# A change to a kernel

A Trainium2 kernel in raw Bass. Each change is traced through the code before it is run; then its result is given, and at the end why.

## The inputs

From the reference program:

~~~python
kernel_name = 'mk_vit_tower_cls_d1_tok_img1024_r4_6bd7bc'
~~~

The reference program's inputs, by name, type and shape:

~~~text
x: float32 [8, 5, 128, 128]
cls_tok: float32 [1, 1, 256]
L0_tok_W: float32 [320, 256]
L0_tok_gamma: float32 [256]
L0_attn_w_qkv: float32 [768, 256]
L0_attn_w_out: float32 [256, 256]
L0_attn_b_out: float32 [256]
L0_ffn_gamma: float32 [256]
L0_ffn_beta: float32 [256]
L0_ffn_router_w: float32 [8, 256]
L0_ffn_W1: float32 [8, 256, 1024]
L0_ffn_W2: float32 [8, 1024, 256]
~~~

## The kernel

This version passes the check below. Parts that the changes do not touch are left out, as marked.

~~~python
from contextlib import ExitStack
import concourse.bass as bass
import numpy as np
from concourse import mybir
F32 = mybir.dt.float32
BF16 = mybir.dt.bfloat16
I32 = mybir.dt.int32
ALU = mybir.AluOpType
ACT = mybir.ActivationFunctionType
AX = mybir.AxisListType
P = 128
B, C, IMG = 8, 5, 128
PATCH = 8
GRID = IMG // PATCH
D = 256
NP_ = GRID * GRID
NTOK = NP_ + 1
ROWS = B * NTOK
HEADS, HD = 16, 16
E, F = 8, 1024
KC = D // P
NFEAT = C * PATCH * PATCH
FC = 64
FPART = [P, P, NFEAT - 2 * P]
BANK = 512
TILES = 2 * B
EPS = 1e-5
TEMP = 1.5
SLOTS = (2 * ROWS + E * (P - 1)) // P
# ... lines 30 to 37 stand in the diff
T_QM = T_KM + 32
T_HM = T_QM + 32
# ... lines 40 to 42 left out
def shape_tables():
# ... lines 44 to 48 left out
    cos = np.cos(ang)[lane % (HD // 2)].astype(np.float32)
    sign = np.where(lane < HD // 2, -1.0, 1.0).astype(np.float32)
    sin = (np.sin(ang)[lane % (HD // 2)] * sign[:, None]).astype(np.float32)
    eye = np.eye(P, dtype=np.float32)
# ... lines 53 to 71 stand in the diff
        tab[:, T_ROW + n] = -1.0 * (p % 32 == HD * (1 - n))
    tab[p, T_KM + 4 * ab + r] = 1
# ... lines 74 to 83 left out
    def __init__(self, eng, sem, apart=None):
        self.eng, self.sem, self.n, self.turn, self.apart = eng, sem, 0, 0, apart
    def done(self, ins, apart=None):
        ins.then_inc(self.sem, 1)
        self.n += 1
        wait(self.eng, self.sem, self.turn + self.n, apart or self.apart)
# ... lines 90 to 94 left out
def wait(eng, sem, value, apart=None):
# ... lines 96 to 99 left out
def vit_block(nc, x, cls_tok, tok_w, tok_gamma, w_qkv, w_out, b_out, f_gamma, f_beta, router_w, w1, w2,
# ... lines 101 to 103 left out
    def at(name, shape, dt, offset):
        return nc.alloc_sbuf_tensor_at(name, shape, dt, offset=offset)
    def size(shape, dt):
        n = 1
        for s in shape[1:]:
            n *= s
        return (n * (2 if dt == BF16 else 4) + 31) // 32 * 32
    class Region:
        def __init__(self, start):
            self.end = start
        def add(self, name, shape, dt=F32):
            t = at(name, shape, dt, self.end)
            self.end += size(shape, dt)
            return t
    with ctx:
        keep = Region(base[0])
        eye = keep.add("eye", [P, P])
        trib = keep.add("trib", [P, P], BF16)
        onesb = keep.add("onesb", [P, P], BF16)
        tab = keep.add("tab", [P, T_END])
# ... lines 124 to 128 left out
        lwt = keep.add("lwt", [P, SLOTS])
        gid = keep.add("gid", [P, SLOTS], I32)
        sid = keep.add("sid", [P, SLOTS], I32)
        eid = keep.add("eid", [1, SLOTS], I32)
        lgt = keep.add("lgt", [P, 17, E])
# ... lines 134 to 136 left out
        lo = Region(keep.end)
# ... lines 138 to 146 left out
        h = lo.add("h", [P, 4, 2, D])
        h1 = lo.add("h1", [P, 2, 2, D])
        xn = lo.add("xn", [P, 2, 2, D])
        xnt = lo.add("xnt", [P, KC, 2 * P])
# ... lines 151 to 157 stand in the diff
        rec = lo.add("rec", [P, NP_ // 32])
# ... lines 159 to 168 stand in the diff
        vblk = hi.add("vblk", [P, HEADS, 32])
        vcr = hi.add("vcr", [P, D])
        cqk = hi.add("cqk", [P, 4])
# ... lines 172 to 231 stand in the diff
        w1c = fx.add("w1c", [P, 2, KC, F])
        ht = fx.add("ht", [P, 2, F // P, P])
        yb = fx.add("yb", [P, 2, D])
        W_EXPERT = KC * F * 4
        w_start = nc.sbuf_usable_end // 64 * 64 - 2 * E * W_EXPERT
        wr = Region(w_start)
        w1_sb = wr.add("w1_sb", [P, E, KC, F])
        w2_sb = wr.add("w2_sb", [P, E, F // P, D])
# ... lines 240 to 245 stand in the diff
        m_ps = [ctx.enter_context(nc.psum_tensor(f"m_ps{n}", [P, BANK], F32)) for n in range(2)]
        bank = [s_ps[:, 0:BANK], s_ps[:, BANK:], st_ps[:, 0:BANK], st_ps[:, BANK:],
                o_ps[0][:, :], o_ps[1][:, :], m_ps[0][:, :], m_ps[1][:, :]]
        xn_rows = nc.dram_tensor("xn_rows", [ROWS, D], F32).ap()
        def sem(name):
            return ctx.enter_context(nc.semaphore(name))
        pool_passed = sem("pool_passed")
        x_in = [sem(f"x_in{n}") for n in range(3)]
# ... lines 254 to 260 stand in the diff
        wt_centred = sem("wt_centred")
        x_turned0, xt_dve, xt_act = sem("x_turned0"), sem("xt_dve"), sem("xt_act")
        setup_ready, setup_act, setup_dve = sem("setup_ready"), sem("setup_act"), sem("setup_dve")
        cls_stats, zc_turned, cls_norm, zc_ready, ztc_ready = sem("cls_stats"), sem("zc_turned"), sem("cls_norm"), sem("zc_ready"), sem("ztc_ready")
        cls_proj, cls_set = sem("cls_proj"), sem("cls_set")
        m_full = [sem("m_full0"), sem("m_full1")]
        m_free = [sem("m_free0"), sem("m_free1")]
        u_stats, g_ready, g_stats, tok_norm, z_ready, h_ready = (
            sem("u_stats"), sem("g_ready"), sem("g_stats"), sem("tok_norm"), sem("z_ready"), sem("h_ready"))
        qr_ready, kr_ready, qm_ready, km_ready = sem("qr_ready"), sem("kr_ready"), sem("qm_ready"), sem("km_ready")
        scq_in = [sem("scq_in0"), sem("scq_in1")]
        s_full, s_max, d_ready, pck_ready = sem("s_full"), sem("s_max"), sem("d_ready"), sem("pck_ready")
        mrow_in = [sem("mrow_in0"), sem("mrow_in1")]
        st_full, exp_done, pv_done, o_turned, oc_ready = (
            sem("st_full"), sem("exp_done"), sem("pv_done"), sem("o_turned"), sem("oc_ready"))
        h1_stats, post_norm, u2_ready, base_ready, xn_ready = (
            sem("h1_stats"), sem("post_norm"), sem("u2_ready"), sem("base_ready"), sem("xn_ready"))
        xn_out, base_out = [sem("xn_out0"), sem("xn_out1")], [sem("base_out0"), sem("base_out1")]
        tail_out = sem("tail_out")
# ... lines 280 to 288 stand in the diff
            sem("g2_ready"), sem("y_ready"), sem("y_added"))
# ... lines 290 to 299 stand in the diff
            i, s = divmod(k, 8)
            uses = []
# ... lines 302 to 333 left out
        def taken(eng, *use):
            _, _, free, n = m_of(*use)
            eng.wait_ge(free, n + 1)
# ... lines 337 to 363 left out
        def _(sp):
# ... lines 365 to 395 left out
            def store_xn(i):
                sp.wait_ge(xn_ready, i + 1)
                dst = xn_rows[i * NP_:(i + 1) * NP_, :].rearrange("(t p) d -> p t d", t=2)
                sp.dma_start(dst, xn[:, i % 2, :, :]).then_inc(xn_out[i % 2], 16)
            for k in range(LAST):
# ... lines 401 to 403 left out
                if s == 0 and has(i):
# ... lines 405 to 410 stand in the diff
                if i == B and s == 7:
# ... lines 412 to 418 stand in the diff
            sp.dma_start(out[ROWS:ROWS + P, :], h1[:, (B - 1) % 2, 0, :]).then_inc(tail_out, 16)
            sp.wait_ge(cxn_ready, 1)
            sp.dma_start(xn_rows[B * NP_:ROWS, :], xnc[:, :]).then_inc(tail_out, 16)
            sp.wait_ge(tail_out, 16 * 3)
            for n in range(2):
                sp.wait_ge(base_out[n], 16 * B // 2)
            sp.wait_ge(y_added, 16 * SLOTS)
        @block.gpsimd
        def _(pool):
# ... lines 428 to 508 left out
            for k in range(LAST):
# ... lines 510 to 527 left out
                if i == B and s == 7:
# ... lines 529 to 541 stand in the diff
                pool.wait_ge(xn_out[n], 16 * B // 2)
# ... lines 543 to 570 left out
        def _(act):
# ... lines 572 to 622 left out
            def mask_k(j):
                act.wait_ge(kr_ready, j + 1)
                for ab in range(2):
                    act.activation(km[:, j % 2, ab, :, :], kr[:, j % 2, :, :], ACT.Identity,
                                   bias=tab[:, T_ROW + ab:T_ROW + ab + 1],
                                   scale=tab[:, T_MASK + ab:T_MASK + ab + 1]).then_inc(km_ready, 1)
            def exp_scores(n):
                act.wait_ge(st_full, n + 1)
                act.activation(pt[:, n % 4, :, :, :].rearrange("p r t q -> p (r t q)"), st_ps[:, :], ACT.Exp,
                               scale=1.0 / HD ** 0.5).then_inc(exp_done, 1)
            def exp_cls(i, c):
# ... lines 634 to 639 stand in the diff
                for t in range(2):
                    act.activation(xn[:, i % 2, t, :], h1[:, i % 2, t, :], ACT.Identity, bias=rp[:, i % 2, 3, t:t + 1],
                                   scale=rp[:, i % 2, 2, t:t + 1]).then_inc(u2_ready, 1)
            def make_base(i):
                for t in range(2):
                    act.activation(h1[:, i % 2, t, :], h1[:, i % 2, t, :], ACT.Identity, bias=rp[:, i % 2, 5, t:t + 1],
                                   scale=rp[:, i % 2, 4, t:t + 1]).then_inc(base_ready, 1)
# ... lines 647 to 663 left out
            for k in range(LAST):
# ... lines 665 to 669 left out
                if s == 7 and has(i + 1):
# ... lines 671 to 676 stand in the diff
                    make_base(i - 3)
# ... lines 678 to 706 left out
                if i == B and s == 6:
                    act.wait_ge(c_post, 1)
                    act.activation(xnc[:, :], h1c[:, :], ACT.Identity, bias=rp[0:B, 2, 3, 0:1],
                                   scale=rp[0:B, 2, 2, 0:1]).then_inc(cu2_ready, 1)
                    act.activation(h1c[:, :], h1c[:, :], ACT.Identity, bias=rp[0:B, 2, 5, 0:1],
                                   scale=rp[0:B, 2, 4, 0:1]).then_inc(cbase_ready, 1)
                if i == B + 1 and s == 1:
# ... lines 714 to 721 stand in the diff
                act.activation(xgt[:, par, :, :], bank[4][:, 0:D].rearrange("p (k q) -> p k q", k=KC),
                               ACT.Copy).then_inc(xgt_ready, 1)
            def silu(t, par):
                wait(act, g2_ready, t - 1)
                for half in range(2):
                    wait(act, g1_ready, 2 * t + half + 1)
                    act.activation(ht[:, par, half * 4:half * 4 + 4, :],
                                   bank[2 * par + half].rearrange("p (c q) -> p c q", c=4), ACT.Silu).then_inc(silu_done, 1)
# ... lines 730 to 736 left out
        def _(dve):
# ... lines 738 to 851 left out
            def set_cls():
# ... lines 853 to 855 left out
                for c in range(KC):
                    dve.tensor_scalar(kcb[:, c, :], tab[:, T_KM:T_KM + 32], cqk[:, 2 + c:3 + c], None, ALU.mult)
                    step.done(dve.tensor_scalar(qcb[:, c, :], tab[:, T_QM:T_QM + 32], cqk[:, c:c + 1], None, ALU.mult))
                    dve.tensor_copy(q128[:, c, :, 8 * c:8 * c + 8],
                                    qcb[:, c, 0:8].unsqueeze(1).to_broadcast([P, B, 8])).then_inc(cls_set, 1)
                hm = tab[0:CR, T_HM:T_HM + HEADS].unsqueeze(2).to_broadcast([CR, HEADS, HD])
                dve.tensor_tensor(out=vblk[0:CR, :, 0:HD], in0=bank[5][0:CR, 0:D].rearrange("p (h i) -> p h i", i=HD),
                                  in1=hm, op=ALU.mult).then_inc(cls_set, 1)
                dve.tensor_copy(vblk[0:CR, :, HD:32], hm).then_inc(cls_set, 1)
                dve.tensor_copy(vcr[0:1, :], bank[5][0:1, 0:D]).then_inc(cls_set, 1)
# ... lines 866 to 871 stand in the diff
            set_cls()
            stats_u(1)
            stats_g(1)
            rotate(0, "q", 0, qr, qr_ready)
# ... lines 876 to 878 left out
            for k in range(LAST):
# ... lines 880 to 910 left out
                if s == 6:
                    if has(i - 2):
                        stats_h1(i - 2)
                    if has(i - 3):
# ... lines 915 to 920 stand in the diff
                    dve.wait_ge(cls_set, CLS_SETS)
                    step.done(dve.tensor_reduce(out=scol[:, 0:1], in_=scq[:, :], op=ALU.max, axis=AX.X))
# ... lines 923 to 934 left out
                if i == B and s == 4:
# ... lines 936 to 939 left out
                    taken(dve, "c_op")
                    moments(3, [h1c[:, :]], mv[:, 3, 1], ch_stats)
                if i == B + 1 and s == 3:
# ... lines 943 to 1037 stand in the diff
                for k in range(KC):
                    dve.tensor_copy(w1c[:, par, k, :], w1_sb[:, e, k, :]).then_inc(w1_ready, 1)
            def scale_y(t, par):
# ... lines 1041 to 1055 stand in the diff
        @block.tensor
        def _(pe):
            def mm(out_, lhs, rhs, start, stop):
                return pe.matmul(out_, lhs, rhs, start=start, stop=stop)
# ... lines 1060 to 1184 left out
            def out_project(i):
                m, full = use_bank("op", i)
                pe.wait_ge(oc_ready, 2 * i + 2)
                for t in range(2):
# ... lines 1189 to 1194 stand in the diff
                for t in range(2):
                    for kk in range(KC):
                        c0 = kk * NP_ + t * P
                        last = pe.transpose(m[:, c0:c0 + P], xn[:, i % 2, t, kk * P:(kk + 1) * P], eye[:, :])
# ... lines 1199 to 1242 left out
            for k in range(LAST):
# ... lines 1244 to 1252 left out
                        project(i + 1, "q")
                if s == 1 and has(i + 2):
# ... lines 1255 to 1260 stand in the diff
                    if has(i):
                        turn_max(i, 0)
# ... lines 1263 to 1314 left out
                if i == B + 1 and s == 2:
                    m, full = use_bank("c_lg")
                    taken(pe, "c_xnt")
# ... lines 1318 to 1335 stand in the diff
                for k in range(KC):
                    last = pe.transpose(bank[4][:, k * P:(k + 1) * P], xg[:, par, k * P:(k + 1) * P], eye[:, :])
                last.then_inc(x_turned, 1)
            def gemm1(t, par):
                wait(pe, xgt_ready, t + 1)
                wait(pe, w1_ready, KC * (t + 1))
                for half in range(2):
                    wait(pe, silu_done, 2 * t - 3 + half)
# ... lines 1344 to 1349 left out
            def gemm2(t, par, e):
                wait(pe, y_ready, t - 1)
                for c in range(F // P):
                    if c % 4 == 0:
                        wait(pe, silu_done, 2 * t + c // 4 + 1)
                    last = mm(bank[5 + par][:, 0:D], ht[:, par, c, :], w2_sb[:, e, c, :], c == 0, c == F // P - 1)
# ... lines 1356 to 1364 stand in the diff
            def tile(t, par, more):
                e_before = expert(t - 1)
                gemm1(t, par)
                if more:
                    turn_g(t + 1, 1 - par)
                gemm2(t - 1, 1 - par, e_before)
# ... lines 1371 to 1388 left out
~~~

## The check

Each version is built for the chip and then run in the instruction-level simulator with its race detector on. The run must end, and the outputs must be finite and agree with the reference within bounds. A version can fail by a data race, a semaphore race, a deadlock, NaN or inf, wrong values, a read of memory that it has not written, or a refusal by the build. The simulator fills memory that was never written with NaN and refuses most reads of bytes that still belong to an earlier tile. The race detector takes semaphore waits and drains, with what follows from them, as order. Queue order serves between TensorE's matmuls and transposes, except in the row-tile case below; on another engine it does not order a compute instruction's write after an earlier compute instruction's read, whatever the distance. It also counts as data races, when nothing orders them, two engines on one PSUM bank and 32-partition quadrant, reads included; two matmuls from different row tiles of one tiling mode into one bank and quadrant; and two Pool instructions in which different Q7 cores both read or both write the same 16 partitions, the cores being counted from each operand's start partition. A wait on an engine's compute instruction covers its earlier compute instructions. Most reads of SBUF or PSUM bytes last written under another tensor's name are refused, padding included.

## Change 1, to the kernel above

~~~diff
--- before.py
+++ after.py
@@ -30,8 +30,9 @@
 CLS = B
 CR = 64
 LAG = 7
-T_DUMMY, T_IDHI, T_IDLO, T_VALID, T_INV, T_DESC, T_J128, T_I128, T_I40, T_RESET = (
-    0, 1, 18, 35, 52, 69, 77, 94, 222, 262)
+GROUPS = ((0, 14), (14, 17))
+T_DUMMY, T_P, T_FIRST, T_VALID, T_INV, T_DESC, T_J128, T_I128, T_I40, T_RESET = (
+    0, 1, 2, 36, 53, 54, 62, 79, 207, 247)
 T_MASK = T_RESET + E * 17
 T_ROW = T_MASK + 2
 T_KM = T_ROW + 2
@@ -53,19 +54,18 @@
     tri = np.triu(np.ones((P, P), np.float32), 1)
     tab = np.zeros((P, T_END), np.float32)
     tab[:, T_DUMMY] = ROWS + p - 1
-    tab[:, T_IDHI:T_IDHI + TILES] = np.arange(TILES) // 2
-    tab[:, T_IDLO:T_IDLO + TILES] = p[:, None] + np.arange(TILES) % 2 * P
-    tab[:, T_IDHI + TILES] = B
-    tab[:, T_IDLO + TILES] = p
+    tab[:, T_P] = p
+    tab[:, T_FIRST:T_FIRST + 34] = np.tile(np.arange(1, 18) * P, 2)
     valid = np.ones((P, 17), np.float32)
     valid[B:, 16] = 0
     tab[:, T_VALID:T_VALID + 17] = valid
-    tab[:, T_INV:T_INV + 17] = (1 - valid) * 8192
+    tab[B:, T_INV] = 8192
     tab[:, T_DESC:T_DESC + E] = E - np.arange(E)
     tab[:, T_J128:T_J128 + 17] = np.arange(17) * P
     tab[:, T_I128:T_I128 + P] = np.arange(P)
     tab[:, T_I40:T_I40 + SLOTS] = np.arange(SLOTS)
-    tab[:, T_RESET:T_RESET + E * 17] = np.tile(np.arange(17) != 0, E)
+    for t0, t1 in GROUPS:
+        tab[:, T_RESET + E * t0:T_RESET + E * t1] = np.tile(np.arange(t1 - t0) != 0, E)
     r, ab = p // 32, p // HD % 2
     for n in range(2):
         tab[:, T_MASK + n] = ab == n
@@ -151,7 +151,6 @@
         h1c = lo.add("h1c", [B, D])
         xnc = lo.add("xnc", [B, D])
         xntc = lo.add("xntc", [P, KC, B])
-        oc_at = lo.end
         oc = lo.add("oc", [P, 2, KC, NP_])
         oq = lo.add("oq", [P, 2, NP_])
         ot = lo.add("ot", [P, NP_])
@@ -159,10 +158,20 @@
         xin = at("xin", [P, C, PATCH, GRID, PATCH], F32, x_at)
         assert x_at + size([P, NFEAT * GRID], F32) <= lo.end
         hi = Region(lo.end)
+        turned = hi.add("turned", [P, 2, KC, NP_])
+        zt = hi.add("zt", [P, KC, NP_])
+        z = hi.add("z", [P, 2, D])
+        g = hi.add("g", [P, 2, 2, D])
+        qr = hi.add("qr", [P, 2, KC, NP_])
+        kr = hi.add("kr", [P, 2, KC, NP_])
+        xs = at("xs", [P, GRID, NFEAT], F32, lo.end)
+        assert lo.end + size([P, NFEAT * GRID], F32) <= hi.end
+        wqkv_t = hi.add("wqkv_t", [P, KC, 3 * D])
+        cos = hi.add("cos", [P, NP_])
+        sin = hi.add("sin", [P, NP_])
+        gam_t = hi.add("gam_t", [P, D])
         pt = hi.add("pt", [P, 4, 2, 2, NP_])
         km = hi.add("km", [P, 2, 2, KC, NP_])
-        xs = at("xs", [P, GRID, NFEAT], F32, lo.end)
-        assert lo.end + size([P, NFEAT * GRID], F32) <= hi.end
         scls = hi.add("scls", [P, 2, NP_])
         mrow = hi.add("mrow", [CR, 2, NP_])
         pck = hi.add("pck", [P, 2, 2, NP_])
@@ -172,60 +181,54 @@
         kcb = hi.add("kcb", [P, KC, 32])
         qcb = hi.add("qcb", [P, KC, 32])
         q128 = hi.add("q128", [P, KC, B, HEADS])
-        zc = hi.add("zc", [CR, D])
-        ztc = hi.add("ztc", [P, KC, CR])
         mx = hi.add("mx", [P, 2, 2, 64])
-        wqkv_t = hi.add("wqkv_t", [P, KC, 3 * D])
-        cos = hi.add("cos", [P, NP_])
-        sin = hi.add("sin", [P, NP_])
-        gam_t = hi.add("gam_t", [P, D])
-        wt = hi.add("wt", [P, 3, D])
-        wmean = hi.add("wmean", [P, 3])
-        usb = hi.add("usb", [P, 2, D])
-        g = hi.add("g", [P, 2, 2, D])
-        z = hi.add("z", [P, 2, D])
-        zt = hi.add("zt", [P, KC, NP_])
-        turned = hi.add("turned", [P, 2, KC, NP_])
-        qr = hi.add("qr", [P, 2, KC, NP_])
-        kr = hi.add("kr", [P, 2, KC, NP_])
         qm = hi.add("qm", [P, 3, 2, KC, NP_])
         vv = hi.add("vv", [P, B, 2, HEADS, 32])
-        xt = hi.add("xt", [P, 3, B, NP_])
-        wq_raw = hi.add("wq_raw", [P, 6, D])
-        wo_in = hi.add("wo_in", [P, KC, D])
-        r_raw = hi.add("r_raw", [E, D])
-        tri_f = hi.add("tri_f", [P, P])
         scq = hi.add("scq", [P, NTOK])
         pcq = hi.add("pcq", [P, NTOK])
         ptc = hi.add("ptc", [P, 2, B, 32])
         ptk = hi.add("ptk", [P, B, 32])
         om = hi.add("om", [P, 2, D])
         scol = hi.add("scol", [P, 4])
-        ro = Region(oc_at)
-        sel = [ro.add(f"sel{k}", [P, 17, E]) for k in range(2)]
+        spent = hi.end
+        zc = hi.add("zc", [CR, D])
+        ztc = hi.add("ztc", [P, KC, CR])
+        wmean = hi.add("wmean", [P, 3])
+        wt = hi.add("wt", [P, 3, D])
+        usb = hi.add("usb", [P, 2, D])
+        xt = hi.add("xt", [P, 3, B, NP_])
+        wq_raw = hi.add("wq_raw", [P, 6, D])
+        wo_in = hi.add("wo_in", [P, KC, D])
+        r_raw = hi.add("r_raw", [E, D])
+        tri_f = hi.add("tri_f", [P, P])
+        ro = Region(lo.end)
+        sel = ro.add("sel", [P, 2, 17, E])
         prob = ro.add("prob", [P, 17, E])
-        tmp8 = ro.add("tmp8", [P, 17, E])
-        col = [ro.add(f"col{k}", [P, 17]) for k in range(3)]
+        tmp8 = ro.add("tmp8", [P, 2, 17, E])
+        col = [ro.add(f"col{k}", [P, 17]) for k in range(2)]
         topw = ro.add("topw", [P, 2, 17])
         mask = ro.add("mask", [P, 17, E], BF16)
-        tot = ro.add("tot", [P, E, 17])
-        cum = ro.add("cum", [P, E, 17])
+        tot = [ro.add(f"tot{n}", [P, E, t1 - t0]) for n, (t0, t1) in enumerate(GROUPS)]
+        cum = [ro.add(f"cum{n}", [P, E, t1 - t0]) for n, (t0, t1) in enumerate(GROUPS)]
         posn = ro.add("posn", [P, 17, E])
-        ntl = ro.add("ntl", [P, 3, E])
+        ntl = ro.add("ntl", [P, 4, E])
         big17 = ro.add("big17", [P, E, 17])
-        pos2 = ro.add("pos2", [P, 2, 17])
-        posi = ro.add("posi", [P, 2, 17], I32)
+        rank = ro.add("rank", [P, 2, 17])
+        rnki = ro.add("rnki", [P, 2, 17], I32)
         poa = ro.add("poa", [P, 2, 17], I32)
         pop = ro.add("pop", [P, 2, 17], I32)
-        poaf = ro.add("poaf", [P, 34])
-        popf = ro.add("popf", [P, 34])
+        poaf = ro.add("poaf", [P, 2, 17])
+        popf = ro.add("popf", [P, 2, 17])
+        slot = ro.add("slot", [P, 2, 17])
         wres = ro.add("wres", [P, 34])
         wpart = ro.add("wpart", [P, 3, 34], BF16)
-        vals = ro.add("vals", [P, 34, 6, SLOTS], BF16)
-        lst = ro.add("lst", [P, 7, SLOTS])
+        ohp = ro.add("ohp", [P, 34, P], BF16)
+        ones = ro.add("ones", [P, 34, SLOTS], BF16)
+        vals = ro.add("vals", [P, 34, 5, SLOTS], BF16)
+        lst = ro.add("lst", [P, 5, SLOTS])
+        idx = ro.add("idx", [P, 2, SLOTS], I32)
         ecmp = ro.add("ecmp", [1, SLOTS, E])
         esum = ro.add("esum", [1, SLOTS])
-        ohp = ro.add("ohp", [P, 34, P], BF16)
         fx = Region(keep.end)
         xg = fx.add("xg", [P, 2, D])
         xgt = fx.add("xgt", [P, 2, KC, P])
@@ -240,6 +243,8 @@
         assert wr.end <= nc.sbuf_usable_end and max(fx.end, ro.end, lo.end) <= w_start, (fx.end, ro.end, lo.end, w_start)
         assert hi.end <= nc.sbuf_usable_end, hi.end
         EARLY = range(E - (wr.end - hi.end) // W_EXPERT, E)
+        MID = range(E - (wr.end - spent) // W_EXPERT, EARLY.start)
+        assert len(MID) == 5
         s_ps = ctx.enter_context(nc.psum_tensor("s_ps", [P, 2 * BANK], F32))
         st_ps = ctx.enter_context(nc.psum_tensor("st_ps", [P, 2 * BANK], F32))
         o_ps = [ctx.enter_context(nc.psum_tensor(f"o_ps{n}", [P, BANK], F32)) for n in range(2)]
@@ -254,7 +259,7 @@
         eye_sem, wt_in, cls_in, gam_in, wq_in, tab_sem, late_in = (
             sem("eye_sem"), sem("wt_in"), sem("cls_in"), sem("gam_in"), sem("wq_in"), sem("tab_sem"), sem("late_in"))
         w_early_in = sem("w_early_in")
-        w_late_in = sem("w_late_in")
+        w_mid_in, w_late_in = sem("w_mid_in"), sem("w_late_in")
         pool_step, dve_step, act_step = sem("pool_step"), sem("dve_step"), sem("act_step")
         cleared, pool_cleared = sem("cleared"), sem("pool_cleared")
         xs_ready = [sem(f"xs_ready{c}") for c in range(C)]
@@ -280,9 +285,9 @@
         c_prob, c_exp = sem("c_prob"), sem("c_exp")
         ch_stats, c_post, cu2_ready, cbase_ready, cxn_ready = (
             sem("ch_stats"), sem("c_post"), sem("cu2_ready"), sem("cbase_ready"), sem("cxn_ready"))
-        ro_d, ex_ready, mask_ready, rank_ready, oh_ready, wp_ready, wv_ready, list_ready, route_done = (
-            sem("ro_d"), sem("ex_ready"), sem("mask_ready"), sem("rank_ready"), sem("oh_ready"),
-            sem("wp_ready"), sem("wv_ready"), sem("list_ready"), sem("route_done"))
+        ro_d, ex_ready, mask_ready, rank_ready, oh_ready, iv_ready, wv_ready, list_ready, wlist_ready, eid_ready, route_done = (
+            sem("ro_d"), sem("ex_ready"), sem("mask_ready"), sem("rank_ready"), sem("oh_ready"), sem("iv_ready"),
+            sem("wv_ready"), sem("list_ready"), sem("wlist_ready"), sem("eid_ready"), sem("route_done"))
         xg_in = [sem("xg_in0"), sem("xg_in1")]
         x_turned, xgt_ready, w1_ready, g1_ready, silu_done, g2_ready, y_ready, y_added = (
             sem("x_turned"), sem("xgt_ready"), sem("w1_ready"), sem("g1_ready"), sem("silu_done"),
@@ -290,10 +295,10 @@
         gid_ready = sem("gid_ready")
         CLEARS = 11
         CLS_SETS = 6
-        OH_CUTS = ((0, 9), (9, 17), (17, 26), (26, 34))
         TAB_DMAS = 3
         LATE_DMAS = 6
         LAST = 8 * (B + 2) + 7
+        AT_TOP, AT_RANK, AT_COUNT = 8 * (B + 1) + 6, 8 * (B + 1) + 7, 8 * (B + 1) + 7
         def has(j):
             return 0 <= j < B
         def m_uses(k):
@@ -405,6 +410,12 @@
                     store_scq(i)
                 if s == 4 and has(i):
                     store_max(i, 0)
+                if s % 4 == 0 and 0 <= (k - 8 * (B - 2) - 4) // 4 < len(MID):
+                    e = MID[(k - 8 * (B - 2) - 4) // 4]
+                    sp.wait_ge(setup_dve, 3)
+                    sp.wait_ge(u_stats, B)
+                    sp.wait_ge(g_ready, B)
+                    sp.dma_start(w2_sb[:, e, :, :], w2_v[:, e, :, :]).then_inc(w_mid_in, 16)
                 if s == 2 and has(i - 3):
                     store_base(i - 3)
                     store_xn(i - 3)
@@ -412,7 +423,7 @@
                     sp.wait_ge(pv_done, 4 * B)
                     for e in range(E):
                         sp.dma_start(w1_sb[:, e, :, :], w1_v[:, e, :, :]).then_inc(w_late_in, 16)
-                    for e in range(EARLY.start):
+                    for e in range(MID.start):
                         sp.dma_start(w2_sb[:, e, :, :], w2_v[:, e, :, :]).then_inc(w_late_in, 16)
             sp.wait_ge(cbase_ready, 1)
             sp.dma_start(out[0:ROWS, :].rearrange("(b n) d -> b n d", n=NTOK)[:, 0, :], h1c[:, :]).then_inc(tail_out, 16)
@@ -529,13 +540,6 @@
                     pool.wait_ge(cu2_ready, 1)
                     step.done(pool.tensor_tensor(out=xnc[:, :], in0=xnc[:, :], in1=gam_f[0:B, :], op=ALU.mult))
                     pool.tensor_tensor(out=xnc[:, :], in0=xnc[:, :], in1=bet_f[0:B, :], op=ALU.add).then_inc(cxn_ready, 1)
-            for k in range(2):
-                half = slice(17 * k, 17 * k + 17)
-                pool.wait_ge(wp_ready, k + 1)
-                for n in range(3):
-                    pool.tensor_tensor(out=vals[:, half, 3 + n, :], in0=vals[:, half, 2, :],
-                                       in1=wpart[:, n, half].unsqueeze(2).to_broadcast([P, 17, SLOTS]),
-                                       op=ALU.mult).then_inc(wv_ready, 1)
             pool.wait_ge(gid_ready, 1)
             pool.wait_ge(tail_out, 16 * 3)
             for n in range(2):
@@ -634,6 +638,10 @@
                 act.wait_ge(d_ready, 2 * i + c + 1)
                 rows = pck[32 * c:32 * c + 8, i % 2, c, :]
                 act.activation(rows, rows, ACT.Exp, scale=1.0 / HD ** 0.5).then_inc(pck_ready, 1)
+            def exp_router(n):
+                t0, t1 = GROUPS[n]
+                act.wait_ge(ro_d, n + 1)
+                act.activation(prob[:, t0:t1, :], tmp8[:, 0, t0:t1, :], ACT.Exp, scale=1.0 / TEMP).then_inc(ex_ready, 1)
             def make_u2(i):
                 act.wait_ge(post_norm, i + 1)
                 wait(act, xn_out[i % 2], 16 * (i // 2))
@@ -671,6 +679,8 @@
                     copy_v(i + 1)
                 if 0 <= k - LAG < 8 * B:
                     exp_scores(k - LAG)
+                if k == 8 * (B + 1) + 7:
+                    exp_router(0)
                 if s == 0 and has(i - 3):
                     make_u2(i - 3)
                 if s == 1 and has(i - 3):
@@ -714,8 +724,7 @@
                     m, full, free, n = m_of("c_xnt")
                     act.wait_ge(full, n + 1)
                     act.activation(xntc[:, :, :], m[:, 0:KC * B].rearrange("p (k b) -> p k b", k=KC), ACT.Copy).then_inc(free, 1)
-            act.wait_ge(ro_d, 1)
-            act.activation(prob[:, :, :], tmp8[:, :, :], ACT.Exp, scale=1.0 / TEMP).then_inc(ex_ready, 1)
+            exp_router(1)
             act.activation(unused[:, :], tab[:, 0:1], ACT.Silu)
             def copy_xgt(t, par):
                 wait(act, x_turned, t + 1)
@@ -866,6 +875,65 @@
             def set_self():
                 dve.wait_ge(cls_proj, 3)
                 dve.tensor_copy(scq[:, NP_:NTOK], bank[0][:, 0:1]).then_inc(cls_set, 1)
+            desc = tab[:, T_DESC:T_DESC + E].unsqueeze(1).to_broadcast([P, 17, E])
+            def top_two(n):
+                t0, t1 = GROUPS[n]
+                nt = t1 - t0
+                def wide(ap):
+                    return ap[:, t0:t1].unsqueeze(2).to_broadcast([P, nt, E])
+                pr, tm, d = prob[:, t0:t1, :], tmp8[:, 0, t0:t1, :], desc[:, t0:t1, :]
+                step.done(dve.tensor_reduce(out=col[0][:, t0:t1], in_=lgt[:, t0:t1, :], op=ALU.max, axis=AX.X))
+                dve.tensor_tensor(out=tm, in0=lgt[:, t0:t1, :], in1=wide(col[0]), op=ALU.subtract).then_inc(ro_d, 1)
+                dve.wait_ge(ex_ready, n + 1)
+                step.done(dve.tensor_reduce(out=col[0][:, t0:t1], in_=pr, op=ALU.add, axis=AX.X))
+                step.done(dve.reciprocal(col[1][:, t0:t1], col[0][:, t0:t1]))
+                step.done(dve.tensor_tensor(out=pr, in0=pr, in1=wide(col[1]), op=ALU.mult))
+                for k in range(2):
+                    step.done(dve.tensor_reduce(out=topw[:, k, t0:t1], in_=pr, op=ALU.max, axis=AX.X))
+                    step.done(dve.tensor_tensor(out=tm, in0=pr, in1=wide(topw[:, k, :]), op=ALU.is_equal))
+                    step.done(dve.tensor_tensor(out=tm, in0=tm, in1=d, op=ALU.mult))
+                    step.done(dve.tensor_reduce(out=col[0][:, t0:t1], in_=tm, op=ALU.max, axis=AX.X))
+                    step.done(dve.tensor_tensor(out=sel[:, k, t0:t1, :], in0=d, in1=wide(col[0]), op=ALU.is_equal))
+                    if k == 0:
+                        step.done(dve.scalar_tensor_tensor(out=pr, in0=sel[:, 0, t0:t1, :], scalar=-4.0, in1=pr,
+                                                           op0=ALU.mult, op1=ALU.add))
+                step.done(dve.tensor_tensor(out=tm, in0=sel[:, 0, t0:t1, :], in1=sel[:, 1, t0:t1, :], op=ALU.add))
+                dve.tensor_tensor(out=mask[:, t0:t1, :], in0=tm, in1=wide(tab[:, T_VALID:T_VALID + 17]),
+                                  op=ALU.mult).then_inc(mask_ready, 1)
+            def count(n):
+                t0, t1 = GROUPS[n]
+                dve.wait_ge(rank_ready, 2 * n + 2)
+                flat = lambda ap: ap[:, :, :].rearrange("p e t -> p (e t)")
+                step.done(dve.tensor_copy(tot[n][:, :, :], bank[1][:, E * t0:E * t1].rearrange("p (t e) -> p e t", e=E)))
+                step.done(dve.tensor_tensor_scan(flat(cum[n]), tab[:, T_RESET + E * t0:T_RESET + E * t1], flat(tot[n]), 0.0,
+                                                 ALU.mult, ALU.add))
+            def ranks(n):
+                t0, t1 = GROUPS[n]
+                nt = t1 - t0
+                rk = rank[:, :, t0:t1]
+                step.done(dve.tensor_tensor(out=tot[n][:, :, :], in0=cum[n][:, :, :], in1=tot[n][:, :, :], op=ALU.subtract))
+                if n == 1:
+                    step.done(dve.tensor_tensor(out=tot[1][:, :, :], in0=tot[1][:, :, :],
+                                                in1=cum[0][:, :, t0 - 1:t0].to_broadcast([P, E, nt]), op=ALU.add))
+                step.done(dve.tensor_tensor(out=posn[:, t0:t1, :], in0=bank[0][:, E * t0:E * t1].rearrange("p (t e) -> p t e", e=E),
+                                            in1=tot[n][:, :, :].rearrange("p e t -> p t e"), op=ALU.add))
+                step.done(dve.tensor_tensor(out=tmp8[:, :, t0:t1, :], in0=sel[:, :, t0:t1, :],
+                                            in1=posn[:, t0:t1, :].unsqueeze(1).to_broadcast([P, 2, nt, E]), op=ALU.mult))
+                step.done(dve.tensor_reduce(out=rk, in_=tmp8[:, :, t0:t1, :], op=ALU.add, axis=AX.X))
+                if n == 1:
+                    step.done(dve.tensor_scalar(rank[:, :, 16], rank[:, :, 16], tab[:, T_INV:T_INV + 1], None, ALU.add))
+                step.done(dve.tensor_copy(rnki[:, :, t0:t1], rk))
+                step.done(dve.tensor_scalar(poa[:, :, t0:t1], rnki[:, :, t0:t1], 7, None, ALU.logical_shift_right))
+                step.done(dve.tensor_scalar(pop[:, :, t0:t1], rnki[:, :, t0:t1], P - 1, None, ALU.bitwise_and))
+                step.done(dve.tensor_copy(poaf[:, :, t0:t1], poa[:, :, t0:t1]))
+                step.done(dve.tensor_copy(popf[:, :, t0:t1], pop[:, :, t0:t1]))
+            def rows_of(n):
+                t0, t1 = GROUPS[n]
+                for k in range(2):
+                    dve.tensor_tensor(out=ohp[:, 17 * k + t0:17 * k + t1, :],
+                                      in0=popf[:, k, t0:t1].unsqueeze(2).to_broadcast([P, t1 - t0, P]),
+                                      in1=tab[:, T_I128:T_I128 + P].unsqueeze(1).to_broadcast([P, t1 - t0, P]),
+                                      op=ALU.is_equal).then_inc(oh_ready, 1)
             stats_u(0)
             stats_g(0)
             dve.wait_ge(tab_sem, 16 * TAB_DMAS)
@@ -915,6 +983,14 @@
                         copy_lgt(i - 3)
                 if s == 7 and has(i - 1):
                     normal(i - 1, 2)
+                if k == AT_TOP:
+                    for b in range(GROUPS[0][1] // 2):
+                        taken(dve, "lg", b)
+                    top_two(0)
+                if k == AT_COUNT:
+                    count(0)
+                    ranks(0)
+                    rows_of(0)
                 if i == B - 1 and s == 2:
                     for n in range(2):
                         dve.wait_ge(scq_in[n], 32 * B // 2)
@@ -943,95 +1019,55 @@
                     m, full, free, n = m_of("c_lg")
                     dve.wait_ge(full, n + 1)
                     dve.tensor_copy(lgt[0:B, TILES, :], m[0:B, 0:E]).then_inc(free, 1)
-            def b17(ap):
-                return ap.unsqueeze(2).to_broadcast([P, 17, E])
-            desc = tab[:, T_DESC:T_DESC + E].unsqueeze(1).to_broadcast([P, 17, E])
             taken(dve, "c_lg")
-            taken(dve, "lg", B - 2)
-            taken(dve, "lg", B - 1)
-            step.done(dve.tensor_reduce(out=col[0][:, :], in_=lgt[:, :, :], op=ALU.max, axis=AX.X))
-            dve.tensor_tensor(out=tmp8[:, :, :], in0=lgt[:, :, :], in1=b17(col[0][:, :]), op=ALU.subtract).then_inc(ro_d, 1)
-            dve.wait_ge(ex_ready, 1)
-            step.done(dve.tensor_reduce(out=col[0][:, :], in_=prob[:, :, :], op=ALU.add, axis=AX.X))
-            step.done(dve.reciprocal(col[1][:, :], col[0][:, :]))
-            step.done(dve.tensor_tensor(out=prob[:, :, :], in0=prob[:, :, :], in1=b17(col[1][:, :]), op=ALU.mult))
-            for k in range(2):
-                step.done(dve.tensor_reduce(out=topw[:, k, :], in_=prob[:, :, :], op=ALU.max, axis=AX.X))
-                step.done(dve.tensor_tensor(out=tmp8[:, :, :], in0=prob[:, :, :], in1=b17(topw[:, k, :]), op=ALU.is_equal))
-                step.done(dve.tensor_tensor(out=tmp8[:, :, :], in0=tmp8[:, :, :], in1=desc, op=ALU.mult))
-                step.done(dve.tensor_reduce(out=col[0][:, :], in_=tmp8[:, :, :], op=ALU.max, axis=AX.X))
-                step.done(dve.tensor_tensor(out=sel[k][:, :, :], in0=desc, in1=b17(col[0][:, :]), op=ALU.is_equal))
+            for b in range(GROUPS[0][1] // 2, B):
+                taken(dve, "lg", b)
+            top_two(1)
+            count(1)
+            ends = [cum[n][:, :, t1 - t0 - 1] for n, (t0, t1) in enumerate(GROUPS)]
+            step.done(dve.tensor_tensor(out=ntl[:, 3, :], in0=ends[0], in1=ends[1], op=ALU.add))
+            step.done(dve.tensor_tensor(out=big17[:, :, :], in0=ntl[:, 3, :].unsqueeze(2).to_broadcast([P, E, 17]),
+                                        in1=tab[:, T_J128:T_J128 + 17].unsqueeze(1).to_broadcast([P, E, 17]), op=ALU.is_gt))
+            step.done(dve.tensor_reduce(out=ntl[:, 0, :], in_=big17[:, :, :], op=ALU.add, axis=AX.X))
+            step.done(dve.tensor_tensor_scan(ntl[:, 1, :], tab[:, T_VALID:T_VALID + E], ntl[:, 0, :], 0.0, ALU.mult, ALU.add))
+            step.done(dve.tensor_tensor(out=ntl[:, 2, :], in0=ntl[:, 1, :], in1=ntl[:, 0, :], op=ALU.subtract))
+            ranks(1)
+            step.done(dve.tensor_tensor(out=tmp8[:, :, :, :], in0=sel[:, :, :, :],
+                                        in1=ntl[:, 2:3, :].unsqueeze(1).to_broadcast([P, 2, 17, E]), op=ALU.mult))
+            step.done(dve.tensor_reduce(out=slot[:, :, :], in_=tmp8[:, :, :, :], op=ALU.add, axis=AX.X))
+            step.done(dve.tensor_tensor(out=slot[:, :, :], in0=slot[:, :, :], in1=poaf[:, :, :], op=ALU.add))
+            def b17n(ap, n):
+                return ap.unsqueeze(2).to_broadcast([P, 17, n])
+            halves = [slice(17 * k, 17 * k + 17) for k in range(2)]
+            for k, half in enumerate(halves):
+                step.done(dve.tensor_tensor(out=ones[:, half, :], in0=b17n(slot[:, k, :], SLOTS),
+                                            in1=tab[:, T_I40:T_I40 + SLOTS].unsqueeze(1).to_broadcast([P, 17, SLOTS]),
+                                            op=ALU.is_equal))
+                dve.tensor_tensor(out=vals[:, half, 0, :], in0=ones[:, half, :],
+                                  in1=b17n(tab[:, T_FIRST + 17 * k:T_FIRST + 17 * k + 17], SLOTS), op=ALU.mult)
+                dve.tensor_scalar(vals[:, half, 1, :], ones[:, half, :], tab[:, T_P:T_P + 1], None, ALU.mult).then_inc(iv_ready, 1)
                 if k == 0:
-                    step.done(dve.scalar_tensor_tensor(out=prob[:, :, :], in0=sel[0][:, :, :], scalar=-4.0,
-                                                       in1=prob[:, :, :], op0=ALU.mult, op1=ALU.add))
-            step.done(dve.tensor_tensor(out=tmp8[:, :, :], in0=sel[0][:, :, :], in1=sel[1][:, :, :], op=ALU.add))
-            dve.tensor_tensor(out=mask[:, :, :], in0=tmp8[:, :, :], in1=b17(tab[:, T_VALID:T_VALID + 17]),
-                              op=ALU.mult).then_inc(mask_ready, 1)
+                    rows_of(1)
+            step.done(dve.tensor_tensor(out=ecmp[:, :, :], in0=ntl[0:1, 1:2, :].to_broadcast([1, SLOTS, E]),
+                                        in1=tab[0:1, T_I40:T_I40 + SLOTS].unsqueeze(2).to_broadcast([1, SLOTS, E]), op=ALU.is_le))
+            step.done(dve.tensor_reduce(out=esum[:, :], in_=ecmp[:, :, :], op=ALU.add, axis=AX.X))
+            dve.tensor_scalar(eid[:, :], esum[:, :], float(E - 1), None, ALU.min).then_inc(eid_ready, 1)
+            row, token, hi, part, free_ = (lst[:, n, :] for n in range(5))
+            dve.wait_ge(list_ready, 1)
+            step.done(dve.tensor_copy(lst[:, 0:2, :], bank[2][:, 0:2 * SLOTS].rearrange("p (v s) -> p v s", v=2)))
+            step.done(dve.tensor_tensor(out=row, in0=row, in1=token, op=ALU.add))
+            step.done(dve.tensor_scalar(token, row, -float(P), 0.0, ALU.add, ALU.max))
+            dve.tensor_copy(gid[:, :], token).then_inc(gid_ready, 1)
             tw = topw[:, :, :].rearrange("p k t -> p (k t)")
             step.done(dve.tensor_copy(wpart[:, 0, :], tw))
             step.done(dve.tensor_tensor(out=wres[:, :], in0=tw, in1=wpart[:, 0, :], op=ALU.subtract))
             step.done(dve.tensor_copy(wpart[:, 1, :], wres[:, :]))
             step.done(dve.tensor_tensor(out=wpart[:, 2, :], in0=wres[:, :], in1=wpart[:, 1, :], op=ALU.subtract))
-            dve.wait_ge(rank_ready, 2)
-            step.done(dve.tensor_copy(tot[:, :, :], bank[1][:, 0:17 * E].rearrange("p (t e) -> p e t", e=E)))
-            step.done(dve.tensor_tensor_scan(cum[:, :, :].rearrange("p e t -> p (e t)"), tab[:, T_RESET:T_RESET + E * 17],
-                                             tot[:, :, :].rearrange("p e t -> p (e t)"), 0.0, ALU.mult, ALU.add))
-            step.done(dve.tensor_tensor(out=tot[:, :, :], in0=cum[:, :, :], in1=tot[:, :, :], op=ALU.subtract))
-            step.done(dve.tensor_tensor(out=big17[:, :, :], in0=cum[:, :, 16:17].to_broadcast([P, E, 17]),
-                                        in1=tab[:, T_J128:T_J128 + 17].unsqueeze(1).to_broadcast([P, E, 17]), op=ALU.is_gt))
-            step.done(dve.tensor_reduce(out=ntl[:, 0, :], in_=big17[:, :, :], op=ALU.add, axis=AX.X))
-            step.done(dve.tensor_tensor_scan(ntl[:, 1, :], tab[:, T_VALID:T_VALID + E], ntl[:, 0, :], 0.0, ALU.mult, ALU.add))
-            step.done(dve.tensor_tensor(out=ntl[:, 2, :], in0=ntl[:, 1, :], in1=ntl[:, 0, :], op=ALU.subtract))
-            step.done(dve.tensor_scalar(ntl[:, 2, :], ntl[:, 2, :], float(P), None, ALU.mult))
-            step.done(dve.tensor_tensor(out=posn[:, :, :], in0=bank[0][:, 0:17 * E].rearrange("p (t e) -> p t e", e=E),
-                                        in1=tot[:, :, :].rearrange("p e t -> p t e"), op=ALU.add))
-            step.done(dve.tensor_tensor(out=posn[:, :, :], in0=posn[:, :, :],
-                                        in1=ntl[:, 2:3, :].to_broadcast([P, 17, E]), op=ALU.add))
-            for k in range(2):
-                step.done(dve.tensor_tensor(out=tmp8[:, :, :], in0=posn[:, :, :], in1=sel[k][:, :, :], op=ALU.mult))
-                step.done(dve.tensor_reduce(out=col[2][:, :], in_=tmp8[:, :, :], op=ALU.add, axis=AX.X))
-                step.done(dve.tensor_tensor(out=pos2[:, k, :], in0=col[2][:, :], in1=tab[:, T_INV:T_INV + 17], op=ALU.add))
-            step.done(dve.tensor_copy(posi[:, :, :], pos2[:, :, :]))
-            step.done(dve.tensor_scalar(poa[:, :, :], posi[:, :, :], 7, None, ALU.logical_shift_right))
-            step.done(dve.tensor_scalar(pop[:, :, :], posi[:, :, :], P - 1, None, ALU.bitwise_and))
-            step.done(dve.tensor_copy(poaf[:, :], poa[:, :, :].rearrange("p k t -> p (k t)")))
-            step.done(dve.tensor_copy(popf[:, :], pop[:, :, :].rearrange("p k t -> p (k t)")))
-            def b17n(ap, n):
-                return ap.unsqueeze(2).to_broadcast([P, 17, n])
-            halves = [slice(17 * k, 17 * k + 17) for k in range(2)]
             for half in halves:
-                dve.tensor_tensor(out=vals[:, half, 2, :], in0=b17n(poaf[:, half], SLOTS),
-                                  in1=tab[:, T_I40:T_I40 + SLOTS].unsqueeze(1).to_broadcast([P, 17, SLOTS]),
-                                  op=ALU.is_equal).then_inc(wp_ready, 1)
-            for k, half in enumerate(halves):
-                dve.wait_ge(wp_ready, k + 1)
-                for n, src in ((0, tab[:, T_IDHI:T_IDHI + 17]), (1, tab[:, T_IDLO:T_IDLO + 17])):
-                    dve.tensor_tensor(out=vals[:, half, n, :], in0=vals[:, half, 2, :], in1=b17n(src, SLOTS), op=ALU.mult)
-                for c0, c1 in OH_CUTS[2 * k:2 * k + 2]:
-                    dve.tensor_tensor(out=ohp[:, c0:c1, :], in0=popf[:, c0:c1].unsqueeze(2).to_broadcast([P, c1 - c0, P]),
-                                      in1=tab[:, T_I128:T_I128 + P].unsqueeze(1).to_broadcast([P, c1 - c0, P]),
-                                      op=ALU.is_equal).then_inc(oh_ready, 1)
-            step.done(dve.tensor_tensor(out=ecmp[:, :, :], in0=ntl[0:1, 1:2, :].to_broadcast([1, SLOTS, E]),
-                                        in1=tab[0:1, T_I40:T_I40 + SLOTS].unsqueeze(2).to_broadcast([1, SLOTS, E]), op=ALU.is_le))
-            step.done(dve.tensor_reduce(out=esum[:, :], in_=ecmp[:, :, :], op=ALU.add, axis=AX.X))
-            step.done(dve.tensor_scalar(eid[:, :], esum[:, :], float(E - 1), None, ALU.min))
-            dve.wait_ge(list_ready, 1)
-            step.done(dve.tensor_copy(lst[:, 0:6, :], bank[2][:, 0:6 * SLOTS].rearrange("p (v s) -> p v s", v=6)))
-            hi, lo, used, row = lst[:, 0, :], lst[:, 1, :], lst[:, 2, :], lst[:, 6, :]
-            step.done(dve.scalar_tensor_tensor(out=row, in0=hi, scalar=float(GRID * GRID), in1=lo,
-                                               op0=ALU.mult, op1=ALU.add))
-            dve.tensor_copy(gid[:, :], row).then_inc(gid_ready, 1)
-            step.done(dve.tensor_tensor(out=lwt[:, :], in0=lst[:, 3, :], in1=lst[:, 4, :], op=ALU.add))
-            step.done(dve.tensor_tensor(out=lwt[:, :], in0=lwt[:, :], in1=lst[:, 5, :], op=ALU.add))
-            step.done(dve.scalar_tensor_tensor(out=row, in0=row, scalar=1.0, in1=hi, op0=ALU.add, op1=ALU.add))
-            step.done(dve.tensor_scalar(lst[:, 4, :], lo, float(GRID * GRID), -float(ROWS + 1), ALU.mult, ALU.add))
-            step.done(dve.scalar_tensor_tensor(out=lst[:, 5, :], in0=hi, scalar=float(B), in1=lst[:, 4, :],
-                                               op0=ALU.is_ge, op1=ALU.mult))
-            step.done(dve.tensor_tensor(out=row, in0=row, in1=lst[:, 5, :], op=ALU.add))
-            step.done(dve.tensor_scalar(used, used, -1.0, 1.0, ALU.mult, ALU.add))
-            step.done(dve.scalar_tensor_tensor(out=row, in0=used, scalar=tab[:, T_DUMMY:T_DUMMY + 1],
-                                               in1=row, op0=ALU.mult, op1=ALU.add))
-            dve.tensor_copy(sid[:, :], row).then_inc(route_done, 1)
+                for n in range(3):
+                    last = dve.tensor_tensor(out=vals[:, half, 2 + n, :], in0=ones[:, half, :], in1=b17n(wpart[:, n, half], SLOTS),
+                                             op=ALU.mult)
+                last.then_inc(wv_ready, 1)
             def copy_w1(t, par):
                 wait(dve, g1_ready, 2 * t - 2)
                 e = dve.value_load(eid[0:1, bass.ds(t, 1)], min_val=0, max_val=E - 1)
@@ -1041,15 +1077,33 @@
                 wait(dve, g2_ready, t + 1)
                 wait(dve, y_added, 16 * (t - 1))
                 dve.tensor_scalar(yb[:, par, :], bank[5 + par][:, 0:D], lwt[:, bass.ds(t, 1)], None, ALU.mult).then_inc(y_ready, 1)
-            dve.wait_ge(route_done, 1)
+            dve.wait_ge(eid_ready, 1)
             dve.wait_ge(tail_out, 16 * 3)
             for n in range(2):
                 dve.wait_ge(xn_out[n], 16 * B // 2)
                 dve.wait_ge(base_out[n], 16 * B // 2)
             dve.wait_ge(w_early_in, 16 * len(EARLY))
-            dve.wait_ge(w_late_in, 16 * (2 * E - len(EARLY)))
+            dve.wait_ge(w_mid_in, 16 * len(MID))
+            dve.wait_ge(w_late_in, 16 * (E + MID.start))
             copy_w1(0, 0)
             copy_w1(1, 1)
+            step.done(dve.tensor_copy(idx[:, 0, :], token))
+            step.done(dve.tensor_scalar(idx[:, 1, :], idx[:, 0, :], 8, None, ALU.logical_shift_right))
+            step.done(dve.tensor_copy(hi, idx[:, 1, :]))
+            step.done(dve.tensor_scalar(free_, row, 0.0, None, ALU.is_equal))
+            step.done(dve.scalar_tensor_tensor(out=row, in0=token, scalar=1.0, in1=hi, op0=ALU.add, op1=ALU.add))
+            step.done(dve.tensor_scalar(part, token, -float(B * NP_), float(NP_), ALU.add, ALU.mult))
+            step.done(dve.tensor_scalar(part, part, -float(ROWS + 1), None, ALU.add))
+            step.done(dve.scalar_tensor_tensor(out=part, in0=hi, scalar=float(B), in1=part, op0=ALU.is_ge, op1=ALU.mult))
+            step.done(dve.tensor_tensor(out=row, in0=row, in1=part, op=ALU.add))
+            step.done(dve.scalar_tensor_tensor(out=row, in0=free_, scalar=tab[:, T_DUMMY:T_DUMMY + 1], in1=row,
+                                               op0=ALU.mult, op1=ALU.add))
+            dve.tensor_copy(sid[:, :], row).then_inc(route_done, 1)
+            dve.wait_ge(wlist_ready, 1)
+            wl = bank[3][:, 0:3 * SLOTS].rearrange("p (v s) -> p v s", v=3)
+            step.done(dve.tensor_copy(lst[:, 2:5, :], wl))
+            step.done(dve.tensor_tensor(out=lwt[:, :], in0=lst[:, 2, :], in1=lst[:, 3, :], op=ALU.add))
+            step.done(dve.tensor_tensor(out=lwt[:, :], in0=lwt[:, :], in1=lst[:, 4, :], op=ALU.add))
             tile_pairs(dve, 0, SLOTS - 2, lambda t, par: (copy_w1(t + 2, par), scale_y(t, par)))
             scale_y(SLOTS - 2, 0)
             scale_y(SLOTS - 1, 1)
@@ -1189,6 +1243,12 @@
                     for c in range(KC):
                         last = mm(m[:, t * D:(t + 1) * D], oc[:, i % 2, c, t * P:(t + 1) * P], wo_t[:, c, :], c == 0, c == KC - 1)
                 last.then_inc(full, 1)
+            def rank_group(n):
+                t0, t1 = GROUPS[n]
+                pe.wait_ge(mask_ready, n + 1)
+                flat = mask[:, t0:t1, :].rearrange("p t e -> p (t e)")
+                mm(bank[0][:, E * t0:E * t1], trib[:, :], flat, True, True).then_inc(rank_ready, 1)
+                mm(bank[1][:, E * t0:E * t1], onesb[:, :], flat, True, True).then_inc(rank_ready, 1)
             def turn_xn(i):
                 m, full = use_bank("xnt", i)
                 pe.wait_ge(xn_ready, i + 1)
@@ -1255,6 +1315,8 @@
                     project_u(i + 2)
                 if s == 2 and has(i + 1):
                     project(i + 1, "k")
+                if k == AT_RANK:
+                    rank_group(0)
                 if s == 3 and has(i - 3):
                     turn_xn(i - 3)
                 if s == 4:
@@ -1318,18 +1380,25 @@
                     for kk in range(KC):
                         last = mm(m[0:B, 0:E], xntc[:, kk, :], r_t[:, kk, :], kk == 0, kk == KC - 1)
                     last.then_inc(full, 1)
-            pe.wait_ge(mask_ready, 1)
-            flat = mask[:, :, :].rearrange("p t e -> p (t e)")
-            mm(bank[0][:, 0:17 * E], trib[:, :], flat, True, True).then_inc(rank_ready, 1)
-            mm(bank[1][:, 0:17 * E], onesb[:, :], flat, True, True).then_inc(rank_ready, 1)
+            rank_group(1)
+            oh_order = [17 * k + t for n in range(2) for k in range(2) for t in range(*GROUPS[n])]
+            oh_start = {17 * k + GROUPS[n][0]: 2 * n + k + 1 for n in range(2) for k in range(2)}
+            iv_order = sorted(range(34), key=lambda c: (c // 17, oh_order.index(c)))
+            got = set()
+            for c in iv_order:
+                if c in oh_start:
+                    pe.wait_ge(oh_ready, oh_start[c])
+                if c // 17 not in got:
+                    got.add(c // 17)
+                    pe.wait_ge(iv_ready, c // 17 + 1)
+                last = mm(bank[2][:, 0:2 * SLOTS], ohp[:, c, :], vals[:, c, 0:2, :].rearrange("p v s -> p (v s)"),
+                          c == iv_order[0], c == iv_order[-1])
+            last.then_inc(list_ready, 1)
             for c in range(34):
-                for n, (c0, _) in enumerate(OH_CUTS):
-                    if c == c0:
-                        pe.wait_ge(oh_ready, n + 1)
                 if c % 17 == 0:
-                    pe.wait_ge(wv_ready, 3 * (c // 17 + 1))
-                last = mm(bank[2][:, 0:6 * SLOTS], ohp[:, c, :], vals[:, c, :, :].rearrange("p v s -> p (v s)"), c == 0, c == 33)
-            last.then_inc(list_ready, 1)
+                    pe.wait_ge(wv_ready, c // 17 + 1)
+                last = mm(bank[3][:, 0:3 * SLOTS], ohp[:, c, :], vals[:, c, 2:5, :].rearrange("p v s -> p (v s)"), c == 0, c == 33)
+            last.then_inc(wlist_ready, 1)
             def turn_g(t, par):
                 wait(pe, xg_in[par], 8 * (t - par) + 16)
                 wait(pe, xgt_ready, t)
@@ -1356,9 +1425,10 @@
                 last.then_inc(g2_ready, 1)
             def expert(t):
                 return pe.value_load(eid[0:1, bass.ds(t, 1)], min_val=0, max_val=E - 1)
-            pe.wait_ge(route_done, 1)
+            pe.wait_ge(eid_ready, 1)
             pe.wait_ge(w_early_in, 16 * len(EARLY))
-            pe.wait_ge(w_late_in, 16 * (2 * E - len(EARLY)))
+            pe.wait_ge(w_mid_in, 16 * len(MID))
+            pe.wait_ge(w_late_in, 16 * (E + MID.start))
             turn_g(0, 0)
             gemm1(0, 0)
             turn_g(1, 1)
~~~

### Trace

1. The hunks in order.
 - Constants: GROUPS (0,14),(14,17); the tab columns are renumbered, with T_P, T_FIRST and a one-column T_INV.
 - Table fill: T_FIRST holds 128..2176 twice; T_RESET is filled per group.
 - SBUF: oc_at is gone. turned, zt, z, g, qr, kr, wqkv_t, cos, sin and gam_t move to the head of hi, and xs overlays the first six. zc through tri_f move past `spent`. ro starts at lo.end.
 - MID w2 loads: w_mid_in on SP at k = 52, 56, ..., 68.
 - Semaphores: iv_ready, wlist_ready, eid_ready added, wp_ready removed. AT_TOP=78, AT_RANK=AT_COUNT=79.
 - Pool: the weight product moves to DVE.
 - ACT: exp_router(0) at k=79, exp_router(1) after the loop.
 - DVE: top_two, count, ranks, rows_of per group; list building split over bank[2] (ids) and bank[3] (weights); sid and lwt finished after copy_w1(0,0) and copy_w1(1,1).
 - PE: rank_group on bank[0] and bank[1]; two list accumulations; expert phase gated by eid_ready in place of route_done.

2. Tab layout: T_FIRST 2..35, T_VALID 36..52, T_INV 53, T_DESC 54..61, T_J128 62..78, T_I128 79..206, T_I40 207..246, T_RESET 247. No overlap. The group fill covers E*0..112 and 112..136, which count(n) slices.

3. Does xs reach a consumer intact? xs is 16*320*4 = 20480 bytes; turned through kr is 4096+2048+2048+4096+4096+4096 = 20480, so the assert holds exactly. xt holds every image for each grid column, so image 0's projection needs all turns of xs first. Tensors derived from it (g, z, turned, qr, kr) follow those reads. wqkv_t starts past xs. The setup lines are left out, but the data dependence gives the order.

4. Does ro hit live bytes? ro sums to 34752 bytes: ohp at 7168..15872, ones to 18592, vals to 32192, the rest to 34752. Under it lie turned..gam_t (29696) and the first 5056 bytes of pt. At k=78 DVE has finished stats_h1(7), so attention for image 7 is complete. The scores, masks and exponentials that read qr, kr and pt feed that result. vals and lst come after the loop. This holds on the printed lines.

5. MID loads: zc..tri_f is 1024+512+32+3072+2048+24576+6144+2048+1024+512 = 40992 bytes, just above 5*8192, so the asserted five fits. The last project_u runs at k=41 (i=5, s=1). SP waits `u_stats` at B and `g_ready` at B. If g_ready counted two per image the latter would be weak; that line is left out, yet the store_max at k=52 follows DVE work of later date than image 7's statistics. (k-52)//4 gives 0..4. The consumers wait `16 * len(MID)`, and `16 * (E + MID.start)` matches the late loop.

6. Can the early router block? DVE at k=78 copies image 6's logits, then raises ro_d to 1 and waits ex_ready 1. ACT reaches exp_router(0) at k=79. ACT's make_u2 for image 7 is at k=80, which is later. PE at k=79 waits mask_ready 1, and DVE count(0) waits rank_ready 2. No cycle shows. Group 0 needs tiles 0..13, images 0..6, all copied by k=78; c_lg at k=75 feeds only tile 16.

7. PSUM for the ranks: rank_group(0) writes bank[0] and bank[1] after mask_ready 1. That follows DVE's last score reads, and through ex_ready the earlier ACT work. rank_group(1) waits mask_ready 2, issued after ranks(0) read both banks. The PSUM page of the Trainium skill says a starting matmul clears the written bits and leaves data, so group 0 columns survive; they were read anyway. count(1) waits rank_ready 4.

8. List values: slot = poa + tile base. T_FIRST multiples of 128 up to 2176 are exact in BF16. row becomes id+128, token is max(row-128, 0), and free_ is row == 0. Invalid rows get 8192, so poa is at least 64 and matches no slot below 40. oh_ready order is group 0 k=0,1 then group 1 k=0,1, values 1..4, matching oh_start. ones is stepped before vals reads it. cum[0][:, :, 13:14] is in range.

9. Who guards bank[2]? DVE copies it to lst before `gid_ready`, and gemm1(1,1) needs the gather that follows gid_ready. That closes.

10. Who guards bank[3]? The reader is `step.done(dve.tensor_copy(lst[:, 2:5, :], wl))` with `wl = bank[3][:, 0:3 * SLOTS]`. It sits after `copy_w1(0, 0)`, `copy_w1(1, 1)` and eleven sid instructions. The writer to test is gemm1, since silu reads `bank[2 * par + half]`: t=1, par=1, half=1 gives bank[3]. What must PE wait for there?
 - `wait(pe, xgt_ready, t + 1)`: 2, fed by the gather, which needs gid.
 - `wait(pe, w1_ready, KC * (t + 1))`: 4, met by copy_w1(1,1), which precedes the wl copy on DVE.
 - `wait(pe, silu_done, 2 * t - 3 + half)`: -1 and 0, no hold.
 - The phase gate: eid_ready, w_early_in, w_mid_in, w_late_in, all independent of wl.

11. Could another path carry the order? route_done is raised by the sid copy, before the wl copy, so even a Pool wait on it would not cover the read. y_ready comes from scale_y, later on DVE, but `tile(1, 1, ...)` runs gemm1 first, and gemm2(0) waits y_ready at -1. The six lines left out in gemm1 would have to hold a wait on DVE's new steps; no printed semaphore is raised after the wl copy before y_ready. In the old code the single list in bank[2] was read before route_done, and PE waited route_done; that wait is what moved.

12. Is the overlap of one kind the check counts? PE writes bank[3] on all 128 partitions and DVE reads the same bank and partitions. The PSUM page of the Trainium skill says a TensorE write with a VectorE read in one bank and quadrant collides, with no arbitration. It is also a plain read against overwrite on the same columns: if PE comes first, the weights are replaced by gemm1 sums.

13. Remaining: lwt is stepped before scale_y on the same engine. sid and route_done come before the scatters, whose Pool lines are left out.

14. The early routing, overlays and MID loads close. The bank[3] read does not: nothing printed orders gemm1(1,1) half 1 after DVE's copy of the weight list. The detector judges by semaphore order, so this should be reported whatever the timing; wrong weights would be only its consequence. The forecast is a data race.

Verdict before the run: it fails with a data race (chance of passing: 7 in 100).

### Result

The version failed with a data race.

~~~text
PsumBankConflict: PSUM bank conflict (core 0): PE WRITE(st_ps) and the earlier DVE READ(st_ps) both use PSUM bank 3, partitions 0-31, and nothing orders them: the earlier instruction is DVE instruction #518 and engine PE is only synchronized with DVE instructions through #506.
Prior Instruction I-2617 : DVE TensorCopy wait:S[wlist_ready]>=1 out=[dt.float32@lst_153_set+80:[[200, 128], [1, 120]]] in=[dt.float32@st_ps_set+512:[[1024, 128], [1, 120]]]  update:S[dve_step]++1
Current Instruction I-4735 :  PE Matmult out=[dt.float32@st_ps_set+512:[[1024, 128], [1, 128]]] in=[dt.float32@xgt_158_set+256:[[512, 128], [1, 128]], dt.float32@w1c_159_set+2560:[[4096, 128], [1, 128]]] start_tensor_calc=True stop_tensor_calc=False tile_size=(128, 128) tile_position=(0, 0) 
~~~

## Trying a fix

Steps 10 and 11 found it: DVE #518 is the `wl` copy, eleven `sid` instructions beyond #506, where `w1_ready` leaves PE; I-4735 is gemm1(1, 1) half 1. The copy and its two sums must precede `copy_w1(1, 1)`, because `hi`, `part` and `free_` reuse `lst` rows 2 to 4.

~~~diff
--- before.py
+++ after.py
@@ -1087,4 +1087,9 @@
             dve.wait_ge(w_late_in, 16 * (E + MID.start))
             copy_w1(0, 0)
+            dve.wait_ge(wlist_ready, 1)
+            wl = bank[3][:, 0:3 * SLOTS].rearrange("p (v s) -> p v s", v=3)
+            step.done(dve.tensor_copy(lst[:, 2:5, :], wl))
+            step.done(dve.tensor_tensor(out=lwt[:, :], in0=lst[:, 2, :], in1=lst[:, 3, :], op=ALU.add))
+            step.done(dve.tensor_tensor(out=lwt[:, :], in0=lwt[:, :], in1=lst[:, 4, :], op=ALU.add))
             copy_w1(1, 1)
             step.done(dve.tensor_copy(idx[:, 0, :], token))
@@ -1100,9 +1105,4 @@
                                                op0=ALU.mult, op1=ALU.add))
             dve.tensor_copy(sid[:, :], row).then_inc(route_done, 1)
-            dve.wait_ge(wlist_ready, 1)
-            wl = bank[3][:, 0:3 * SLOTS].rearrange("p (v s) -> p v s", v=3)
-            step.done(dve.tensor_copy(lst[:, 2:5, :], wl))
-            step.done(dve.tensor_tensor(out=lwt[:, :], in0=lst[:, 2, :], in1=lst[:, 3, :], op=ALU.add))
-            step.done(dve.tensor_tensor(out=lwt[:, :], in0=lwt[:, :], in1=lst[:, 4, :], op=ALU.add))
             tile_pairs(dve, 0, SLOTS - 2, lambda t, par: (copy_w1(t + 2, par), scale_y(t, par)))
             scale_y(SLOTS - 2, 0)
~~~

gemm1(1, 1) waits for `w1_ready` at 4, whose last increments now follow the bank[3] read. gemm1(0, 0) writes only banks 0 and 1. PE raises `wlist_ready` before its expert phase from inputs DVE has already made, so the earlier wait closes no cycle. Both sums are stepped before the `sid` arithmetic reuses the `lst` rows. No count or space changes; the remaining risk is a fault hidden in the left-out Pool lines or in the later tiles. Chance of passing: 88 in 100.

The patched version passed the check.

The pass confirms that the list read, moved ahead of `copy_w1(1, 1)`, is covered by PE's wait for `w1_ready` 4; the patched version was not run on a chip. It cures the fault. "Must precede `copy_w1(1, 1)`" is too strict: a list in a bank that the expert phase leaves alone would also do. The reason given there is also the wrong one: the reuse of `lst` rows 2 to 4 only asks that the two sums come before the `sid` arithmetic, while the copy stands before `copy_w1(1, 1)` because PE waits for the `w1_ready` raised there. Given up is the overlap of `copy_w1(1, 1)` and the `sid` steps with the weight-list matmuls.

## Why change 1 failed

The rule is in the message and in the Trainium skill's PSUM page: a TensorE write and a VectorE read of one bank and quadrant need an order. In the kernel before the change the only list sat in `bank[2]` and was copied before `route_done`, for which PE waited; the change makes PE wait for `eid_ready`, raised earlier. That page has such overlap raise `PSUM_COLLISION` with wrong reads, and a copy that comes after the write would read gemm1 sums, so a chip could return wrong weights if its timing brings the two together or puts the write first.

The trace in hindsight. Steps 10 and 11 decided it, and the cause is the real one.

Step 11 is false in "no printed semaphore is raised after the wl copy before y_ready": the copy and both `lwt` adds raise `dve_step`, and the printed lambda puts `copy_w1(t + 2, par)`, raising `w1_ready`, before the first `scale_y`. `gemm1(1, 1)` asks for `w1_ready` 4 only, so the finding stands.

Step 7 is false in "ranks(0) read both banks": `ranks` reads `bank[0]`; `count(0)` reads `bank[1]`, earlier on DVE.

Steps 3 to 6, 7, 9 and 13 rested partly on left-out lines. The message settles the doubt in step 11 about the six lines left out of `gemm1`: they hold no such wait. The patched version's pass covers the overlays and early routing in the simulator.

To carry over. When a result is split so that a later phase may start on an earlier semaphore, list each PSUM bank the later phase writes and find, for every read that now comes after that semaphore, a wait that the writing engine makes before its write and that covers the read.
